# A change to a kernel

A Trainium2 kernel in raw Bass. Each change is traced through the code before it is run; then its result is given, and at the end why.

## The inputs

From the reference program:

~~~python
kernel_name = 'mk_decoder_preln_d2_seqx_r4_066f32'
~~~

The reference program's inputs, by name, type and shape:

~~~text
x: float32 [2, 512, 256]
ctx_1024: float32 [2, 1024, 256]
mask_Bx1x1xS2_if1: int32 [2, 1, 1, 1024]
L0_attn_norm_w: float32 [256]
L0_attn_r_w1: float32 [32, 256]
L0_attn_r_b1: float32 [32]
L0_attn_r_w2: float32 [3, 32]
L0_attn_r_b2: float32 [3]
L0_attn_in_proj_w: float32 [1160, 256]
L0_attn_conv_w: float32 [640, 4]
L0_attn_conv_b: float32 [640]
L0_attn_dt_bias: float32 [8]
L0_attn_A_log: float32 [8]
L0_attn_D_param: float32 [8]
L0_attn_gnorm_w: float32 [512]
L0_attn_out_proj_w: float32 [256, 512]
L0_xattn_wq: float32 [256, 256]
L0_xattn_bq: float32 [256]
L0_xattn_wk: float32 [256, 256]
L0_xattn_bk: float32 [256]
L0_xattn_wv: float32 [256, 256]
L0_xattn_bv: float32 [256]
L0_xattn_wo: float32 [256, 256]
L0_xattn_bo: float32 [256]
L0_ffn_w_router: float32 [256, 8]
L0_ffn_b_router: float32 [8]
L0_ffn_w1: float32 [8, 256, 512]
L0_ffn_b1: float32 [8, 512]
L0_ffn_w2: float32 [8, 512, 256]
L0_ffn_b2: float32 [8, 256]
L1_attn_proj_q: float32 [8, 256, 128]
L1_attn_proj_k: float32 [256, 128]
L1_attn_proj_v: float32 [256, 128]
L1_attn_proj_o: float32 [8, 256, 128]
L1_xattn_Wq: float32 [256, 256]
L1_xattn_Wkv: float32 [32, 256]
L1_xattn_Wc: float32 [256, 256]
L1_ffn_Wr: float32 [8, 256]
L1_ffn_W1: float32 [8, 256, 1024]
L1_ffn_b1: float32 [8, 1024]
L1_ffn_Wo: float32 [1024, 256]
L1_ffn_bo: float32 [256]
L1_ffn_gamma: float32 [256]
L1_ffn_beta: float32 [256]
~~~

## The kernel

This version passes the check below. Parts that the changes do not touch are left out, as marked.

~~~python
from contextlib import ExitStack
import concourse.bass as bass
from concourse import mybir
ALU = mybir.AluOpType
ACT = mybir.ActivationFunctionType
AX = mybir.AxisListType
F32 = mybir.dt.float32
BF16 = mybir.dt.bfloat16
I32 = mybir.dt.int32
U32 = mybir.dt.uint32
U16 = mybir.dt.uint16
P = 128
B, S, D = 2, 512, 256
T = B * S
NT = T // P
TB = S // P
AREA = 16384
EARLY = 8488
KD = D // P
BANK = 512
class Chain:
    def __init__(self, eng, sem):
        self.eng, self.sem, self.n = eng, sem, 0
    def link(self, ins):
        self.n += 1
        ins.then_inc(self.sem, 1)
        self.eng.wait_ge(self.sem, self.n)
# ... lines 28 to 55 left out
    def __init__(self, sh, sem):
        self.sh = sh
        self.st6_ready, self.var_ready, self.eps_added, self.rstd_ready = (
            sem("next_" + n) for n in ("st6_ready", "var_ready", "eps_added", "rstd_ready"))
# ... lines 60 to 67 left out
    def gpsimd(self, pool):
        inverse_deviations_gpsimd(pool, self.sh.mhalf, self.sh.mv, self.sh.rstd, self.LN_EPS,
                                  self.var_ready, self.eps_added, self.rstd_ready)
def transposes_tensor(pe, PS, XN, ident, ready, per_batch, done, loaded=None):
# ... lines 72 to 84 left out
    def __init__(self, whole):
        self.whole, self.used = whole, 0
    def take(self, shape, dt=F32):
# ... lines 88 to 102 left out
        self.F = 512 if self.first else 1024
# ... lines 104 to 107 left out
        self.A = A
        self.loaded = ctx.enter_context(nc.semaphore(self.pre + "weights_loaded"))
        self.loads = (2 if self.first else 1) * self.EXP
# ... lines 111 to 113 left out
        F = self.F
# ... lines 115 to 120 left out
    def __init__(self, nc):
        self.nc, self.held = nc, []
    def enter_context(self, semaphore):
        handle = semaphore.__enter__()
        self.held.append((semaphore, handle))
        return handle
# ... lines 127 to 130 left out
        for lo, hi in zip(starts, ends):
            self.nc.all_engine_barrier(sems_to_clear=range(lo, hi))
        for semaphore, _ in self.held:
            semaphore.__exit__(None, None, None)
def mamba_stage(nc, ctx, sh, A):
    HEADS, HD, DI, DS, TAPS = 8, 64, 512, 64, 4
# ... lines 137 to 143 left out
    PS, X, XN, XT, ident, identb = sh.PS, sh.X, sh.XN, sh.XT, sh.ident, sh.identb
    stage = ExitStack()
    mhalf = sh.mhalf
    def sb(name, shape, dt=F32):
        return stage.enter_context(nc.sbuf_tensor("m_" + name, shape, dt))
    def sem(name):
        return ctx.enter_context(nc.semaphore("m_" + name))
# ... lines 151 to 175 left out
    ab, sp, dt, dA, La, R1, wend, expLa, dec, dw = (
        sb(n, [P, NT, HEADS]) for n in ("ab", "sp", "dt", "dA", "La", "R1", "wend", "expLa", "dec", "dw"))
# ... lines 178 to 186 left out
    E, W = ([area.take([P, HEADS, P]) for n in range(2)] for name in "EW")
# ... lines 188 to 191 left out
        sem(n) for n in ("set_done", "var_ready", "eps_added", "rstd_ready", "normed"))
    xT_done, xT_ready, masks_made = sem("xT_done"), sem("xT_ready"), sem("masks_made")
    hid_mm, hid_ready, hidB_ready, lg_mm, lg_ready, pr_exp, pr_ready = (
        sem(n) for n in ("hid_mm", "hid_ready", "hidB_ready", "lg_mm", "lg_ready", "pr_exp", "pr_ready"))
    dt_mm, dt_taken, dtT_mm, sp_ready, negA_ready, dA_ready = (
        sem(n) for n in ("dt_mm", "dt_taken", "dtT_mm", "sp_ready", "negA_ready", "dA_ready"))
    nwc_in, dev_ready = sem("nwc_in"), sem("dev_ready")
    la_mm, wend_ready, ltok_ready, lp_mm, lp_ready, dl_ready, dec_ready, dw_ready, dr_ready = (
        sem(n) for n in ("la_mm", "wend_ready", "ltok_ready", "lp_mm", "lp_ready", "dl_ready", "dec_ready",
                         "dw_ready", "dr_ready"))
    proj_done, proj_taken, conv_ready, silu_ready = (
        sem(n) for n in ("proj_done", "proj_taken", "conv_ready", "silu_ready"))
    bg_mm, bg_ready = sem("bg_mm"), sem("bg_ready")
    xh_mm, xd_ready, xt_copied, xds_ready, xhd_ready = (
        sem(n) for n in ("xh_mm", "xd_ready", "xt_copied", "xds_ready", "xhd_ready"))
    d_mm, e_ready, w_ready, y_mm, y_ready, yg_ready = (
        sem(n) for n in ("d_mm", "e_ready", "w_ready", "y_mm", "y_ready", "yg_ready"))
    i_mm, t1_ready, t1_sum, st_mm, sd_ready, st_ready = (
        sem(n) for n in ("i_mm", "t1_ready", "t1_sum", "st_mm", "sd_ready", "st_ready"))
# ... lines 211 to 761 left out
HEADS, HD = 16, 16
GH = 4
NG = HEADS // GH
UNITS = B * NG
# ... lines 766 to 792 stand in the diff
        self.MT = sb("MT", [P, TB, GH, MW], BF16)
# ... lines 794 to 800 stand in the diff
                             "st_done", "exp_done", "av_done", "o_copied", "oT_done", "o_normed", "rc_ready"))
        self.m_final, self.mt_set, self.q_upper_ready = sem("m_final"), sem("mt_set"), sem("q_upper_ready")
    def ahead(self, u, kt):
        n = (u + 1) * self.C + kt + 1
        return divmod(n, self.C) if n < UNITS * self.C else (None, None)
    def sync(self, sp, load, between):
        for u in range(2):
            load(u, u)
        between()
        for u in range(2, UNITS):
            if u >= 3:
                sp.wait_ge(self.av_done, (u - 2) * self.KT)
            load(u, u % 3)
    def tensor(self, pe, between=None, meanwhile=None, prologue=None, during=None, before_maxima=None):
        PS, KT, C = self.PS, self.KT, self.C
        def scores(u, c, j):
# ... lines 817 to 827 stand in the diff
            if kt == 0:
                half = GH // 2
# ... lines 830 to 837 stand in the diff
                if u > 0:
# ... lines 839 to 845 stand in the diff
        def maxima_transposes(u):
            pe.wait_ge(self.m_ready, u + 1)
            if u >= 2:
                pe.wait_ge(self.o_normed, u - 1)
            for qt in range(TB):
                last = pe.transpose(PS[:, 7, :].bitcast(BF16)[:, qt * P:(qt + 1) * P],
                                    self.MT[:, qt, :, :].rearrange("p j c -> p (j c)"), self.identb[:, :])
            last.then_inc(self.mT_done, 1)
        def output_transposes(u):
            pe.wait_ge(self.o_copied, u + 1)
            if u + 1 < UNITS:
                pe.wait_ge(self.q_ready, (u + 2) * GH // 2)
                pe.wait_ge(self.q_upper_ready, (u + 2) * GH // 2)
# ... lines 859 to 893 left out
        for u in range(UNITS):
            step(u)
        values(UNITS - 1, KT - 1)
        output_transposes(UNITS - 1)
    def set_ones(self, dve):
# ... lines 899 to 905 stand in the diff
            for j in range(GH):
                n = (u * C + c) * GH + j
                dve.wait_ge(self.s_done, n + 1)
                dve.tensor_reduce(self.mx[:, qt, j, half:half + 1], PS[:, n % MB, :], AX.X,
                                  ALU.max).then_inc(self.max_done, 1)
        def negated(u):
            dve.wait_ge(self.max_done, (u + 1) * (GH * C))
# ... lines 913 to 923 left out
            dve.scalar_tensor_tensor(out=self.MT[:, :, :, 1], in0=self.m[:, :, :], scalar=-1.0,
                                     in1=self.MT[:, :, :, 0], op0=ALU.mult,
                                     op1=ALU.subtract).then_inc(self.m_ready, 1)
# ... lines 927 to 933 stand in the diff
            src = PS[:, 7, :].rearrange("p (t j c) -> p t j c", t=TB, j=GH)
            dve.wait_ge(self.oT_done, u + 1)
            dve.reciprocal(self.rc[:, :, :], src[:, :, :, HD]).then_inc(self.rc_ready, 1)
# ... lines 937 to 942 left out
        def step(u):
            for kt in range(KT):
# ... lines 945 to 947 left out
                    if c == C - 1:
                        negated(v)
                if kt == KT - 1 and u + 1 < UNITS:
# ... lines 951 to 956 stand in the diff
                prologue(dve, c)
        negated(0)
        maxima(1, 0)
        if between:
            between()
# ... lines 962 to 964 left out
        meanwhile()
        normalise(UNITS - 1)
    def scalar(self, act, during=None):
        PS, KT = self.PS, self.KT
# ... lines 969 to 975 stand in the diff
            act.wait_ge(self.av_done, (u + 1) * KT)
            if u > 0:
                act.wait_ge(self.oT_done, u)
            act.activation(self.Oraw[:, :], PS[:, 6, :], ACT.Copy).then_inc(self.o_copied, 1)
        def step(u):
            for kt in range(KT):
                n = u * KT + kt
                for j in range(GH):
                    x = n * GH + j
                    act.wait_ge(self.st_done, x + 1)
                    if n >= 2 and j == 0:
                        act.wait_ge(self.av_done, n - 1)
# ... lines 988 to 991 left out
                if during:
                    during(act, u, kt)
                if kt == KT - 1 and u + 1 < UNITS:
                    tails(u + 1)
        tails(0)
# ... lines 997 to 1053 stand in the diff
        self.following = NextStatistics(sh, sem)
        self.at, self.sh, self.w, self.w_in, self.w_loads = at, sh, w, w_in, w_loads
        self.o_placed, self.oT_done, self.oT_ready, self.out_mm, self.out_taken = (
            sem("po_" + n) for n in ("o_placed", "oT_done", "oT_ready", "out_mm", "out_taken"))
# ... lines 1058 to 1085 left out
    def tensor(self, pe):
        self.transposes(pe, 1)
        self.project(pe, range(TB, NT))
    def vector(self, dve, b):
        sh = self.sh
        dve.wait_ge(self.at.o_normed, (b + 1) * NG)
        if self.biased is not None:
            dve.wait_ge(self.biased, 1)
        dve.tensor_copy(sh.XN[:, b * TB:(b + 1) * TB, :].rearrange("p t (g c) -> p g t c", g=NG),
                        self.at.Otok[:, b * NG:(b + 1) * NG, :, :]).then_inc(self.o_placed, 1)
# ... lines 1096 to 1103 left out
class Norm:
    def __init__(self, nc, ctx, sh, name):
        self.sh, self.xn_loaded = sh, None
        self.xn_ready, self.xT_done, self.xT_ready = (
            ctx.enter_context(nc.semaphore(name + n)) for n in ("xn_ready", "xT_done", "xT_ready"))
    def vector(self, dve):
        normalise_vector(dve, self.sh.X, self.sh.XN, self.sh.mv, self.sh.rstd, None, self.xn_ready)
    def tensor(self, pe):
        transposes_tensor(pe, self.sh.PS, self.sh.XN, self.sh.ident, self.xn_ready, 1, self.xT_done, self.xn_loaded)
    def scalar(self, act):
        for g in range(KD * B):
            b, k = divmod(g, KD)
            act.wait_ge(self.xT_done, g + 1)
            act.activation(self.sh.XT[:, k, b * S:(b + 1) * S], self.sh.PS[:, g, :], ACT.Copy).then_inc(self.xT_ready, 1)
class EarlyKeys:
    NK = 1024
    RING = (6, 5, 3, 4, 7)
    FIRST = 2
    def __init__(self, nc, ctx, sh, A):
        def sem(n):
            return ctx.enter_context(nc.semaphore("keys_" + n))
        early = Area(sh.early)
        self.PS, self.A = sh.PS, A
        self.ctxT = early.take([P, KD, B * self.NK])
        self.wq, self.wk, self.wv = (early.take([P, KD, D]) for _ in range(3))
# ... lines 1129 to 1137 left out
        A, NK = self.A, self.NK
# ... lines 1139 to 1147 left out
    def chunk(self, pe, n, bank):
        b, m, half = n // 4, n // 2 % 2, n % 2
        c0 = b * self.NK + half * BANK
        for k in range(KD):
            last = pe.matmul(bank, self.wk[:, k, m * P:(m + 1) * P], self.ctxT[:, k, c0:c0 + BANK],
                             start=(k == 0), stop=(k == KD - 1))
        last.then_inc(self.mm, 1)
# ... lines 1155 to 1159 left out
KEY_SLOTS = ((0, 3, 5), (1, 4), (2,))
QUERY_SLOTS = ((0, 1, 2), (3, 4), (5,))
def cross_stage(nc, ctx, sh, A):
    NK = 1024
    PS, X, XN, XT, keys = sh.PS, sh.X, sh.XN, sh.XT, sh.keys
    stage = ExitStack()
    def sb(name, shape, dt=F32):
        return stage.enter_context(nc.sbuf_tensor("c_" + name, shape, dt))
    def sem(name):
        return ctx.enter_context(nc.semaphore("c_" + name))
    area = Area(sh.area)
    KT = NK // P
    wo, bo = sb("wo", [P, KD, D]), sb("bo", [P, D])
    VB = sb("VB", [P, UNITS, KT, GH, VW])
    loads = 1 + sum(map(len, KEY_SLOTS)) + 1 + sum(map(len, QUERY_SLOTS))
    at = Attention(nc, ctx, stage, PS, "c_a", NK, GH, sh.ident, sh.identb, loads)
    at.V = VB
    ctxT, ind, wq, wv, bq, bk = keys.ctxT, keys.mask, keys.wq, keys.wv, keys.bq, keys.bk
    bvc, bvo = area.take([P, KD, P]), area.take([P, D])
    ktail = area.take([TAIL_ROWS, B, NK], BF16)
    KP = [area.take([P, B, KD, NK], BF16) for _ in range(3)]
    QP = [area.take([P, KD, T], BF16) for _ in range(3)]
    F, R = ([area.take([P, BANK]) for _ in range(4)] for _ in "FR")
# ... lines 1183 to 1185 left out
    xn_ready, xT_done, xT_ready = sem("xn_ready"), sem("xT_done"), sem("xT_ready")
    wo_in, tails_set, v_ones = sem("wo_in"), sem("tails_set"), sem("v_ones")
    q_mm, v_mm, bo_mm = sem("q_mm"), sem("v_mm"), sem("bo_mm")
    k_taken, q0_taken, a_taken = sem("k_taken"), sem("q0_taken"), sem("a_taken")
    p0_ready, p1_ready, p2_ready, r_ready = sem("p0_ready"), sem("p1_ready"), sem("p2_ready"), sem("r_ready")
    far_r_ready, far_p2_ready, xb_ready = sem("far_r_ready"), sem("far_p2_ready"), sem("xb_ready")
# ... lines 1192 to 1215 left out
        b, kt = divmod(t, KT)
# ... lines 1217 to 1222 left out
    projection = OutputProjection(at, sh, sem, wo, wo_in, 3, xb_ready)
# ... lines 1224 to 1226 left out
            def tails(u):
                sp.dma_start(at.Qs[u % 3][TAIL:ROWS, :, :].rearrange("r h n -> r (h n)").bitcast(U16),
                             A["q_tail"]).then_inc(at.loaded[u % 3], 16)
                sp.wait_ge(tails_set, u // NG + 1)
                sp.dma_start(at.Ks[u % 3][TAIL:ROWS, :, :], ktail[:, u // NG, :].unsqueeze(1)
                             .to_broadcast([TAIL_ROWS, GH, NK])).then_inc(at.loaded[u % 3], 16)
# ... lines 1233 to 1237 left out
            def query_part(u, p):
                b, g = divmod(u, NG)
                src = QP[p][g % 2 * 64:g % 2 * 64 + 64, g // 2, b * S:(b + 1) * S]
                for slot in QUERY_SLOTS[p]:
                    sp.dma_start(at.Qs[u % 3][slot * HD:(slot + 1) * HD, :, :], src).then_inc(at.loaded[u % 3], 16)
# ... lines 1243 to 1268 left out
            def last_part(i):
                pool.wait_ge(p1_ready, len(near) + i + 1)
                pool.tensor_tensor(part(*far[i], 2), R[i % 4], part(*far[i], 1), ALU.subtract).then_inc(far_p2_ready, 1)
# ... lines 1272 to 1295 left out
            def take_keys(n, f):
                b, m, half = n // 4, n // 2 % 2, n % 2
                dve.wait_ge(keys.mm, n + 1)
                dve.scalar_tensor_tensor(out=f, in0=bank("k", n), scalar=bk[:, m:m + 1],
                                         in1=ind[:, b, half * BANK:(half + 1) * BANK], op0=ALU.add,
                                         op1=ALU.mult).then_inc(k_taken, 1)
# ... lines 1302 to 1323 left out
            def prologue(dve, c):
                for n in {0: (5,), 2: (6,), 3: (7,)}.get(c, ()):
                    take_far_keys(n)
# ... lines 1327 to 1335 left out
            def first_part(c, f):
                act.activation(part(*c, 0), f, ACT.Copy).then_inc(p0_ready, 1)
# ... lines 1338 to 1347 left out
            def take_queries(n):
                i = far.index(("q", n))
                if i >= 4:
                    act.wait_ge(far_r_ready, i - 3)
                act.wait_ge(q_mm, n + 1)
                act.activation(F[i % 4], bank("q", n), ACT.Identity, bias=bq[:, n % KD:n % KD + 1]).then_inc(a_taken, 1)
# ... lines 1354 to 1429 left out
            def make_queries(n):
                dst = ring("q", n)
                b, m = divmod(n, KD)
                pe.wait_ge(xT_ready, KD * (b + 1))
                for k in range(KD):
                    last = pe.matmul(dst, wq[:, k, m * P:(m + 1) * P], XT[:, k, b * S:(b + 1) * S],
                                     start=(k == 0), stop=(k == KD - 1))
                last.then_inc(q_mm, 1)
# ... lines 1438 to 1486 left out
def shared_kv_stage(nc, ctx, sh, A):
    H, DK = 8, 128
# ... lines 1489 to 1498 left out
    PS, X, XN, XT = sh.PS, sh.X, sh.XN, sh.XT
    stage = ExitStack()
    def sb(name, shape, dt=F32):
        return stage.enter_context(nc.sbuf_tensor("s_" + name, shape, dt))
    def sem(name):
        return ctx.enter_context(nc.semaphore("s_" + name))
    nm = Norm(nc, ctx, sh, "s_n")
    nm.xn_loaded = sh.xn_back
    following = NextStatistics(sh, sem)
    wq, wo = sb("wq", [P, H, KD, DK]), sb("wo", [P, H, D])
    wk, wv = sb("wk", [P, KD, DK]), sb("wv", [P, KD, DK])
    KTr, V = sb("KT", [P, T]), sb("V", [P, NT, DK])
# ... lines 1511 to 1518 left out
    kv_mm, k_ready, v_ready = sem("kv_mm"), sem("k_ready"), sem("v_ready")
    q_mm, q_ready = sem("q_mm"), sem("q_ready")
    s_mm, mx_ready, nmx_ready, p_ready, rs_ready, pn_ready, t_mm, pt_ready = (
        sem(n) for n in ("s_mm", "mx_ready", "nmx_ready", "p_ready", "rs_ready", "pn_ready", "t_mm", "pt_ready"))
    o_mm, o_ready, y_mm, y_taken = sem("o_mm"), sem("o_ready"), sem("y_mm"), sem("y_taken")
    with stage, nc.Block() as block:
# ... lines 1525 to 1620 left out
        def _(pe):
# ... lines 1622 to 1688 left out
            for g in range(STEPS):
                n, qt = divmod(g, TB)
# ... lines 1691 to 1702 left out
class Context:
    def __init__(self, nc, ctx, A):
        def sb(n, shape):
            return ctx.enter_context(nc.sbuf_tensor("ctx_" + n, shape, F32))
        NK = A["h_ctxT"].shape[2]
# ... lines 1708 to 1711 left out
        self.rows = nc.dram_tensor("ctx_rows", [NK, 2 * HD], F32, kind="Internal").ap()
        self.loaded, self.mm, self.ready, self.stored = (
            ctx.enter_context(nc.semaphore("ctx_" + n)) for n in ("loaded", "mm", "ready", "stored"))
        self.A = A
    def load(self, sp):
        sp.dma_start(self.w[:, :, :], self.A["h_wkv"]).then_inc(self.loaded, 16)
        sp.dma_start(self.ctxT[:, :, :], self.A["h_ctxT"]).then_inc(self.loaded, 16)
    def tensor(self, pe, bank):
        pe.wait_ge(self.loaded, 32)
        for t in range(self.NKT):
            for k in range(KD):
                last = pe.matmul(bank[:, t * 2 * HD:(t + 1) * 2 * HD], self.ctxT[:, k, t * P:(t + 1) * P],
                                 self.w[:, k, :], start=(k == 0), stop=(k == KD - 1), skip_group_check=True)
        last.then_inc(self.mm, 1)
    def vector(self, dve, bank):
        dve.wait_ge(self.mm, 1)
        dve.tensor_copy(self.kv[:, :, :], bank.rearrange("p (t c) -> p t c", t=self.NKT)).then_inc(self.ready, 1)
    def store(self, sp):
        sp.wait_ge(self.ready, 1)
        sp.dma_start(self.rows.rearrange("(t p) c -> p t c", p=P), self.kv[:, :, :]).then_inc(self.stored, 16)
def hard_cross_stage(nc, ctx, sh, A):
    NK = 1024
    PS, X, XN, XT = sh.PS, sh.X, sh.XN, sh.XT
    stage = ExitStack()
    def sb(name, shape, dt=F32):
        return stage.enter_context(nc.sbuf_tensor("h_" + name, shape, dt))
# ... lines 1738 to 1880 stand in the diff
                if i >= 2:
                    pe.wait_ge(idx_ready, i - 1)
# ... lines 1883 to 1907 stand in the diff
    def __init__(self, nc, ctx, stage, PS, pre, bank):
        def sb(n, shape, dt=F32):
            return stage.enter_context(nc.sbuf_tensor(pre + n, shape, dt))
        def sem(n):
            return ctx.enter_context(nc.semaphore(pre + n))
        W = self.W
        self.bank = PS[:, bank, :]
# ... lines 1915 to 1921 left out
        self.R = sb("R", [P, NT, P], BF16)
        self.V = sb("V", [P, NT, 2, W], BF16)
        self.d, self.src = sb("d", [P, W]), sb("src", [P, W], U32)
        self.V_ready, self.R_ready, self.mm, self.src_ready = (sem(n) for n in ("V_ready", "R_ready", "mm", "src_ready"))
    def vector(self, dve, c, slotf):
        W = self.W
# ... lines 1928 to 1931 left out
        c.link(dve.scalar_tensor_tensor(out=self.r[:, :], in0=self.tile1[:, :], scalar=-float(P), in1=slotf[:, :],
                                        op0=ALU.mult, op1=ALU.add))
# ... lines 1934 to 1940 left out
        dve.tensor_scalar(self.V[:, :, 0, :], self.TH[:, :, :], self.rowid, None, ALU.mult).then_inc(self.V_ready, 1)
        dve.tensor_tensor(self.V[:, :, 1, :], self.TH[:, :, :], self.next_tile.unsqueeze(2).to_broadcast(wide),
                          ALU.mult).then_inc(self.V_ready, 1)
    def tensor(self, pe):
        pe.wait_ge(self.V_ready, 2)
        for i in range(NT):
            pe.wait_ge(self.R_ready, i // TB + 1)
            last = pe.matmul(self.bank[:, 0:2 * self.W], self.R[:, i, :], self.V[:, i, :, :].rearrange("p a w -> p (a w)"),
                             start=(i == 0), stop=(i == NT - 1))
        last.then_inc(self.mm, 1)
    def vector_sources(self, dve, c):
        W = self.W
        dve.wait_ge(self.mm, 1)
        c.link(dve.tensor_copy(self.d[:, :], self.bank[:, 0:W]))
        c.link(dve.scalar_tensor_tensor(out=self.d[:, :], in0=self.bank[:, W:2 * W], scalar=float(P), in1=self.d[:, :],
                                        op0=ALU.mult, op1=ALU.add))
        dve.tensor_scalar(self.src[:, :], self.d[:, :], -float(P), 0.0, ALU.add, ALU.max).then_inc(self.src_ready, 1)
def experts0_stage(nc, ctx, sh, A):
    sh.context = Context(nc, sh.held, A)
    weights = sh.weights[0]
    EXP, F, KF = weights.EXP, weights.F, weights.KF
    TILES = SLOT_TILES
    RING = 3
    PS, X, XN, XT = sh.PS, sh.X, sh.XN, sh.XT
    stage = ExitStack()
    def sb(name, shape, dt=F32):
        return stage.enter_context(nc.sbuf_tensor("e_" + name, shape, dt))
    def sem(name):
        return ctx.enter_context(nc.semaphore("e_" + name))
    nm = Norm(nc, ctx, sh, "e_n")
# ... lines 1971 to 1979 left out
    top, first_of = sb("top", [P, NT]), sb("first_of", [P, NT])
# ... lines 1981 to 1983 left out
    parts = [sb(f"prob{n}", [P, NT], BF16) for n in range(3)]
# ... lines 1985 to 1998 left out
    XB = [sb(f"XB{n}", [P, D]) for n in range(2)]
# ... lines 2000 to 2004 left out
        sem(n) for n in ("const_in", "small_in", "b_in", "ones_set", "trib_made"))
    own, lg_mm, oh_ready, lg_ready, ex_ready, rank_mm, ext_ready = (
        sem(n) for n in ("own", "lg_mm", "oh_ready", "lg_ready", "ex_ready", "rank_mm", "ext_ready"))
    rows_stored, dest_ready, vp_ready, prob_mm, prob_ready = (
        sem(n) for n in ("rows_stored", "dest_ready", "vp_ready", "prob_mm", "prob_ready"))
    xsT_mm, xsT_ready, w1_mm, h_sum, hT_mm, hT_ready, w2_mm = (
        sem(n) for n in ("xsT_mm", "xsT_ready", "w1_mm", "h_sum", "hT_mm", "hT_ready", "w2_mm"))
    xb_ready, z_ready, st_ready, var_ready, eps_added, rstd_ready, out_ready = (
        sem(n) for n in ("xb_ready", "z_ready", "st_ready", "var_ready", "eps_added", "rstd_ready", "out_ready"))
# ... lines 2014 to 2264 left out
def experts1_stage(nc, ctx, sh, A):
    sh.held.close()
    weights = sh.weights[1]
    EXP, F, KF = weights.EXP, weights.F, weights.KF
# ... lines 2269 to 2272 left out
    PS, X, XN, XT = sh.PS, sh.X, sh.XN, sh.XT
    SR = sh.XX[:, :].rearrange("p (t c) -> p t c", t=NT)
    stage = ExitStack()
    def sb(name, shape, dt=F32):
        return stage.enter_context(nc.sbuf_tensor("g_" + name, shape, dt))
    def sem(name):
        return ctx.enter_context(nc.semaphore("g_" + name))
    nm = Norm(nc, ctx, sh, "g_n")
# ... lines 2281 to 2290 left out
    top, first_of = sb("top", [P, NT]), sb("first_of", [P, NT])
# ... lines 2292 to 2300 left out
    at_e, lo, hi, here = sb("at_e", [P, 16, EXP]), sb("lo", [P, 16]), sb("hi", [P, 16]), sb("here", [P, 16])
# ... lines 2302 to 2620 left out
def layouts(np, I):
# ... lines 2622 to 2627 left out
    def rows(v):
# ... lines 2629 to 2650 left out
    A["m_dtb"], A["m_Alog"] = I["L0_attn_dt_bias"][:, None], rows(I["L0_attn_A_log"])
    A["m_D"] = rows(np.repeat(I["L0_attn_D_param"], 64))
    A["m_gw"] = cols(I["L0_attn_gnorm_w"])
    A["m_win"] = ktile(I["L0_attn_in_proj_w"].T)
# ... lines 2655 to 2661 stand in the diff
        A["c_w" + n] = ktile(I["L0_xattn_w" + n].T)
    for n in ("c_wq", "c_wk"):
        A[n] = dim_major(A[n])
    A["c_bq"], A["c_bk"] = cols(dim_major(I["L0_xattn_bq"])), cols(dim_major(I["L0_xattn_bk"]))
    A["c_bv"] = np.repeat(cols(I["L0_xattn_bv"])[:, :, None], P, 2)
# ... lines 2667 to 2697 left out
def constants(nc, ctx, sh, A):
    sh.const_in = ctx.enter_context(nc.semaphore("const_in"))
    sh.x_in = [ctx.enter_context(nc.semaphore(f"x_in{b}")) for b in range(B)]
    mhalf_set = ctx.enter_context(nc.semaphore("mhalf_set"))
# ... lines 2702 to 2711 left out
def decoder(nc, A, out, stages=None):
    ctx = ExitStack()
    with ctx:
# ... lines 2715 to 2718 left out
        sh.XT = ctx.enter_context(nc.sbuf_tensor("XT", [P, KD, T], F32))
# ... lines 2720 to 2722 left out
        sh.ident = ctx.enter_context(nc.sbuf_tensor("ident", [P, P], F32))
        sh.identb = ctx.enter_context(nc.sbuf_tensor("identb", [P, P], BF16))
        sh.area = ctx.enter_context(nc.sbuf_tensor("area", [P, AREA], F32))
# ... lines 2726 to 2753 left out
~~~

## The check

Each version is built for the chip and then run in the instruction-level simulator with its race detector on. The run must end, and the outputs must be finite and agree with the reference within bounds. A version can fail by a data race, a semaphore race, a deadlock, NaN or inf, wrong values, a read of memory that it has not written, or a refusal by the build. The simulator fills memory that was never written with NaN and refuses most reads of bytes that still belong to an earlier tile.

## Change 1, to the kernel above

~~~diff
--- before.py
+++ after.py
@@ -766,27 +766,22 @@
 VW = HD + 1
 MW = 32
 NBLK = 6
-K_ROWS = (2, 1, 0)
-Q_ROWS = (0, 1, 2, 0)
-K_RUNS = (0, HD, 2 * HD)
-Q_RUNS = (0, 0, 3 * HD)
-STACK_RUNS = (0, 3 * HD, 5 * HD, NBLK * HD + 3)
 TAIL = NBLK * HD
 TAIL_ROWS = 3
 ROWS = TAIL + TAIL_ROWS
-K_DRAM, Q_DRAM = len(K_ROWS) * HD + TAIL_ROWS, len(Q_ROWS) * HD + TAIL_ROWS
 MASKED = 2.0 ** 32
 MB, XB = 3, 3
 class Attention:
-    def __init__(self, nc, ctx, stage, PS, name, NK, KH, ident, identb, loads):
+    def __init__(self, nc, ctx, stage, PS, name, NK, KH, ident, identb, loads, NQ=3, NKB=3):
         def sb(n, shape, dt=F32):
             return stage.enter_context(nc.sbuf_tensor(name + n, shape, dt))
         def sem(n):
             return ctx.enter_context(nc.semaphore(name + n))
         self.PS, self.ident, self.identb, self.loads = PS, ident, identb, loads
         self.NK, self.KT, self.C, self.KH = NK, NK // P, TB * NK // BANK, KH
-        self.Qs = [sb(f"Qs{n}", [ROWS, GH, S], BF16) for n in range(3)]
-        self.Ks = [sb(f"Ks{n}", [ROWS, KH, NK], BF16) for n in range(3)]
+        self.Qs = [sb(f"Qs{n}", [ROWS, GH, S], BF16) for n in range(NQ)]
+        self.Ks = [sb(f"Ks{n}", [ROWS, KH, NK], BF16) for n in range(NKB)]
+        self.NQ, self.key_buffer, self.value_unit, self.wait_keys = NQ, lambda u: u % NKB, lambda u: u, None
         self.E = [sb(f"E{n}", [P, GH, S]) for n in range(2)]
         self.mx = sb("mx", [P, TB, GH, 2])
         self.m = sb("m", [P, TB, GH])
@@ -794,7 +789,7 @@
         self.Oraw = sb("Oraw", [P, S])
         self.rc = sb("rc", [P, TB, GH])
         self.Otok = sb("Otok", [P, UNITS, TB, GH * HD])
-        self.loaded = [sem(f"loaded{n}") for n in range(3)]
+        self.loaded = [sem(f"loaded{n}") for n in range(NQ)]
         (self.s_done, self.max_done, self.m_ready, self.mT_done, self.q_ready,
          self.st_done, self.exp_done, self.av_done, self.o_copied, self.oT_done, self.o_normed, self.rc_ready) = (
             sem(n) for n in ("s_done", "max_done", "m_ready", "mT_done", "q_ready",
@@ -817,11 +812,13 @@
             n = (u * C + c) * GH + j
             qt, half = divmod(c, C // TB)
             if c == 0 and j == 0:
-                pe.wait_ge(self.loaded[u % 3], (u // 3 + 1) * (16 * self.loads))
+                pe.wait_ge(self.loaded[u % self.NQ], (u // self.NQ + 1) * (16 * self.loads))
+                if self.wait_keys:
+                    self.wait_keys(pe, u)
             if n >= MB:
                 pe.wait_ge(self.max_done, n - MB + 1)
-            pe.matmul(PS[:, n % MB, :], self.Qs[u % 3][:, j, qt * P:(qt + 1) * P],
-                      self.Ks[u % 3][:, j % self.KH, half * BANK:(half + 1) * BANK],
+            pe.matmul(PS[:, n % MB, :], self.Qs[u % self.NQ][:, j, qt * P:(qt + 1) * P],
+                      self.Ks[self.key_buffer(u)][:, j % self.KH, half * BANK:(half + 1) * BANK],
                       start=True, stop=True).then_inc(self.s_done, 1)
         def transposed_scores(u, kt, j):
             n = (u * KT + kt) * GH + j
@@ -830,8 +827,8 @@
                 pe.wait_ge(self.q_ready if j < half else self.q_upper_ready, u * half + j % half + 1)
             if n >= XB:
                 pe.wait_ge(self.exp_done, n - XB + 1)
-            pe.matmul(PS[:, MB + n % XB, :], self.Ks[u % 3][:, j % self.KH, kt * P:(kt + 1) * P],
-                      self.Qs[u % 3][:, j, :], start=True, stop=True).then_inc(self.st_done, 1)
+            pe.matmul(PS[:, MB + n % XB, :], self.Ks[self.key_buffer(u)][:, j % self.KH, kt * P:(kt + 1) * P],
+                      self.Qs[u % self.NQ][:, j, :], start=True, stop=True).then_inc(self.st_done, 1)
         def values(u, kt):
             if kt == 0:
                 self.wait_values(pe, u // NG)
@@ -839,7 +836,7 @@
                     pe.wait_ge(self.o_copied, u)
             pe.wait_ge(self.exp_done, (u * KT + kt + 1) * GH)
             for j in range(GH):
-                last = pe.matmul(PS[32 * j:32 * j + VW, 6, :], self.V[:, u, kt, j % self.KH, :],
+                last = pe.matmul(PS[32 * j:32 * j + VW, 6, :], self.V[:, self.value_unit(u), kt, j % self.KH, :],
                                  self.E[kt % 2][:, j, :], start=(kt == 0), stop=(kt == KT - 1),
                                  skip_group_check=True)
             last.then_inc(self.av_done, 1)
@@ -899,7 +896,7 @@
         dve.memset(self.MT[:, :, :, :], 0.0).then_inc(self.mt_set, 1)
         dve.wait_ge(self.mt_set, 1)
         dve.memset(self.MT[:, :, :, 2], 1.0).then_inc(self.mt_set, 1)
-    def vector(self, dve, between=None, meanwhile=None, prologue=None):
+    def vector(self, dve, between=None, meanwhile=None, prologue=None, during=None):
         PS, C, KT = self.PS, self.C, self.KT
         def maxima(u, c):
             qt, half = divmod(c, C // TB)
@@ -927,7 +924,7 @@
         def upper_tails(u):
             dve.wait_ge(self.mT_done, u + 1)
             for j in range(GH // 2, GH):
-                dve.tensor_copy(self.Qs[u % 3][TAIL:ROWS, j, :],
+                dve.tensor_copy(self.Qs[u % self.NQ][TAIL:ROWS, j, :],
                                 PS[32 * j:32 * j + TAIL_ROWS, 7, :].bitcast(BF16)[:, 0:S]
                                 ).then_inc(self.q_upper_ready, 1)
         def normalise(u):
@@ -951,6 +948,8 @@
                     upper_tails(u + 1)
                 if kt == 2 and u > 0:
                     normalise(u - 1)
+                if during:
+                    during(dve, u, kt)
         for c in range(C):
             maxima(0, c)
             if prologue:
@@ -969,7 +968,7 @@
         def tails(u):
             act.wait_ge(self.mT_done, u + 1)
             for j in range(GH // 2):
-                act.activation(self.Qs[u % 3][TAIL:ROWS, j, :],
+                act.activation(self.Qs[u % self.NQ][TAIL:ROWS, j, :],
                                PS[32 * j:32 * j + TAIL_ROWS, 7, :].bitcast(BF16)[:, 0:S],
                                ACT.Copy).then_inc(self.q_ready, 1)
         def copy_output(u):
@@ -997,57 +996,6 @@
         for u in range(UNITS):
             step(u)
         copy_output(UNITS - 1)
-class Splitter:
-    def __init__(self, nc, ctx, space, name, dst, rows, n):
-        self.F, self.R = [space[:, i, :] for i in range(2)], [space[:, 2 + i, :] for i in range(2)]
-        self.dst, self.rows, self.n = dst, rows, n
-        self.f_ready, self.p0_ready, self.r_ready, self.p1_ready, self.p2_ready = (
-            ctx.enter_context(nc.semaphore(f"{name}{s}"))
-            for s in ("f_ready", "p0_ready", "r_ready", "p1_ready", "p2_ready"))
-    def buffer(self, dve, n):
-        if n >= 2:
-            dve.wait_ge(self.r_ready, n - 1)
-        return self.F[n % 2][0:self.rows[n]]
-    def scalar(self, act, lo, hi):
-        for n in range(lo, hi + 1):
-            if n < hi:
-                act.wait_ge(self.f_ready, n + 1)
-                act.activation(self.dst(n, 0), self.F[n % 2][0:self.rows[n]], ACT.Copy).then_inc(self.p0_ready, 1)
-            if n > lo:
-                act.wait_ge(self.r_ready, n)
-                act.activation(self.dst(n - 1, 1), self.R[(n - 1) % 2][0:self.rows[n - 1]],
-                               ACT.Copy).then_inc(self.p1_ready, 1)
-    def rest(self, dve, n):
-        f, r = self.F[n % 2][0:self.rows[n]], self.R[n % 2][0:self.rows[n]]
-        dve.wait_ge(self.p0_ready, n + 1)
-        if n >= 2:
-            dve.wait_ge(self.p2_ready, n - 1)
-        dve.tensor_tensor(r, f, self.dst(n, 0), ALU.subtract).then_inc(self.r_ready, 1)
-    def gpsimd(self, pool, lo, hi):
-        for n in range(lo, hi):
-            r = self.R[n % 2][0:self.rows[n]]
-            pool.wait_ge(self.p1_ready, n + 1)
-            pool.tensor_tensor(self.dst(n, 2), r, self.dst(n, 1), ALU.subtract).then_inc(self.p2_ready, 1)
-K_STORES, Q_STORES = 2 * len(K_ROWS), 2 * len(Q_ROWS)
-def store_query_tails(sp, A, q_stack, done):
-    sp.dma_start(q_stack[:, Q_DRAM - TAIL_ROWS:, :, :].rearrange("u r h n -> r u (h n)").bitcast(U16),
-                 A["q_tail"].unsqueeze(1).to_broadcast([TAIL_ROWS, UNITS, GH * S])).then_inc(done, 16)
-def store_parts(sp, stack, order, parts, b, done):
-    groups = NG // KD
-    for slot, part in enumerate(order):
-        for g in range(groups):
-            dst = stack[b * NG:(b + 1) * NG, slot * HD:(slot + 1) * HD, :, :]
-            dst = dst.rearrange("(m g) d h n -> g (d h) m n", m=KD)[g]
-            src = parts(part)[g * GH * HD:(g + 1) * GH * HD, :, :]
-            sp.dma_start(dst, src).then_inc(done, 16)
-def load_unit(sp, at, q_stack, k_stack):
-    def load(u, buf):
-        for dst, src, runs in ((at.Ks[buf], k_stack, K_RUNS), (at.Qs[buf], q_stack, Q_RUNS)):
-            for r, row in enumerate(runs):
-                lo, hi = STACK_RUNS[r], STACK_RUNS[r + 1]
-                sp.dma_start(dst[lo:hi, :, :], src[bass.ds(u, 1), row:row + hi - lo, :, :]
-                             .rearrange("u r h n -> r (u h) n")).then_inc(at.loaded[buf], 16)
-    return load
 class OutputProjection:
     def __init__(self, at, sh, sem, w, w_in, w_loads, biased=None):
         self.biased = biased
@@ -1738,143 +1686,183 @@
     def sem(name):
         return ctx.enter_context(nc.semaphore("h_" + name))
     nm = Norm(nc, ctx, sh, "h_n")
-    wc = sb("wc", [P, KD, D])
-    VB = sb("VB", [P, UNITS, TB, 1, VW])
-    at = Attention(nc, ctx, stage, PS, "h_a", S, 1, sh.ident, sh.identb, 6)
-    at.V = VB
+    wq, wc = sb("wq", [P, KD, D]), sb("wc", [P, KD, D])
+    V = sb("V", [P, B, TB, 1, VW])
+    NQ = 4
+    loads = 1 + sum(map(len, QUERY_SLOTS))
+    at = Attention(nc, ctx, stage, PS, "h_a", S, 1, sh.ident, sh.identb, loads, NQ, B)
+    at.V, at.value_unit, at.key_buffer = V, lambda u: u // NG, lambda u: u // NG
     ctxT = sh.context.ctxT
-    wq = sb("wq", [P, KD, D])
     QF = sb("QF", [P, KD, T])
     QP = [sb(f"QP{n}", [P, KD, T], BF16) for n in range(3)]
-    KP = [sb(f"KP{n}", [HD, B, S], BF16) for n in range(3)]
+    R = [at.E[1][:, n, :] for n in range(KD * B)]
     top = sb("top", [P, NT, 8])
     idx = sb("idx", [P, NT, 8], U32)
     row = sb("row", [P, NT], U32)
     GM = sb("GM", [P, NT, 2 * HD])
-    q_stack = nc.dram_tensor("h_q_stack", [UNITS, Q_DRAM, GH, S], BF16, kind="Internal").ap()
-    k_stack = nc.dram_tensor("h_k_stack", [UNITS, K_DRAM, 1, S], BF16, kind="Internal").ap()
+    KR = sb("KR", [P, NT, HD])
+    KS = sb("KS", [P, NT, ROWS + 1], BF16)
     w_in, wc_in = sem("w_in"), sem("wc_in")
-    qf_mm, qf_ready = sem("qf_mm"), sem("qf_ready")
+    q_mm, qf_ready = sem("q_mm"), sem("qf_ready")
+    p0_ready, r_ready, p1_ready, p2_ready = (sem(n) for n in ("p0_ready", "r_ready", "p1_ready", "p2_ready"))
+    far_r_ready, far_p2_ready = sem("far_r_ready"), sem("far_p2_ready")
     sc_mm, top_ready, idx_ready, row_ready = (sem(n) for n in ("sc_mm", "top_ready", "idx_ready", "row_ready"))
-    kT_mm, v_ones, v_ready = (sem(n) for n in ("kT_mm", "v_ones", "v_ready"))
-    tail_stored = sem("tail_stored")
-    k_stored = [sem(f"k_stored{b}") for b in range(B)]
-    q_stored = [sem(f"q_stored{b}") for b in range(B)]
+    ends_set, ks_own, ks_ready, kT_mm, k_ready, v_ready = (
+        sem(n) for n in ("ends_set", "ks_own", "ks_ready", "kT_mm", "k_ready", "v_ready"))
     found = [sem(f"found{b}") for b in range(B)]
     NQC = B * KD
     at.wait_values = lambda pe, b: pe.wait_ge(v_ready, b + 1)
-    def dst(n, part):
-        if n < NQC:
-            b, m = divmod(n, KD)
-            return QP[part][:, m, b * S:(b + 1) * S]
-        return KP[part][:, n - NQC, :]
-    LATER = 2
-    spl = Splitter(nc, ctx, at.E[1][:, :, :], "h_s", dst, [P] * NQC + [HD] * B, NQC + B)
     projection = OutputProjection(at, sh, sem, wc, wc_in, 1)
+    def chunk(n):
+        b, m = divmod(n, KD)
+        return slice(None), m, slice(b * S, (b + 1) * S)
+    def query_bank(n):
+        return PS[:, (4, 5, 0, 1)[n], :]
+    def score_banks(i):
+        return PS[:, 4 + 2 * (i % 2):6 + 2 * (i % 2), :]
+    def key_bank(b):
+        return PS[0:ROWS, (3, 7)[b], :].bitcast(BF16)[:, 0:S]
     with stage, nc.Block() as block:
         @block.sync
         def _(sp):
             sp.dma_start(wq[:, :, :], A["h_wq"]).then_inc(w_in, 16)
             sp.dma_start(wc[:, :, :], A["h_wc"]).then_inc(wc_in, 16)
-            store_query_tails(sp, A, q_stack, tail_stored)
-            def spread(rows, src):
-                units = rows[:, :, 0, :].rearrange("u r n -> r u n")
-                return units, src.unsqueeze(1).to_broadcast([src.shape[0], rows.shape[0], S])
-            d, src = spread(k_stack[:, K_DRAM - TAIL_ROWS:, :, :], A["h_k_tail"])
-            sp.dma_start(d.bitcast(U16), src).then_inc(tail_stored, 16)
-            for b in range(B):
-                sp.wait_ge(spl.p2_ready, (b + 1) * KD)
-                store_parts(sp, q_stack, Q_ROWS, lambda part: QP[part][:, :, b * S:(b + 1) * S], b, q_stored[b])
-            def store_k(b):
-                sp.wait_ge(spl.p2_ready, NQC + b + 1)
-                for slot, part in enumerate(K_ROWS):
-                    d, src = spread(k_stack[b * NG:(b + 1) * NG, slot * HD:(slot + 1) * HD, :, :], KP[part][:, b, :])
-                    sp.dma_start(d, src).then_inc(k_stored[b], 16)
-            def rest():
-                store_k(1)
-                sp.wait_ge(k_stored[1], 16 * len(K_ROWS))
-                sp.wait_ge(q_stored[1], 16 * Q_STORES)
-                sp.wait_ge(v_ready, B)
-            store_k(0)
-            sp.wait_ge(tail_stored, 16 * 2)
-            sp.wait_ge(k_stored[0], 16 * len(K_ROWS))
-            sp.wait_ge(q_stored[0], 16 * Q_STORES)
-            sp.wait_ge(v_ready, 1)
-            at.sync(sp, load_unit(sp, at, q_stack, k_stack), rest)
+            def tails(u):
+                sp.dma_start(at.Qs[u % NQ][TAIL:ROWS, :, :].rearrange("r h n -> r (h n)").bitcast(U16),
+                             A["q_tail"]).then_inc(at.loaded[u % NQ], 16)
+            def query_part(u, p):
+                b, g = divmod(u, NG)
+                src = QP[p][g % 2 * 64:g % 2 * 64 + 64, g // 2, b * S:(b + 1) * S]
+                for slot in QUERY_SLOTS[p]:
+                    sp.dma_start(at.Qs[u % NQ][slot * HD:(slot + 1) * HD, :, :], src).then_inc(at.loaded[u % NQ], 16)
+            for u in range(NQ):
+                tails(u)
+            for u in range(UNITS):
+                n = u // 2
+                if u >= NQ:
+                    sp.wait_ge(at.av_done, (u - NQ + 1) * at.KT)
+                    tails(u)
+                for p in range(3):
+                    if n == 0:
+                        sp.wait_ge((p0_ready, p1_ready, p2_ready)[p], 1)
+                    else:
+                        sp.wait_ge(far_p2_ready, n)
+                    query_part(u, p)
         @block.gpsimd
         def _(pool):
-            pool.memset(VB[:, :, :, :, :], 1.0).then_inc(v_ones, 1)
-            spl.gpsimd(pool, 0, NQC)
+            pool.memset(V[:, :, :, :, HD:VW], 1.0).then_inc(ends_set, 1)
+            pool.memset(KS[:, :, TAIL:TAIL + 2], 1.0).then_inc(ends_set, 1)
+            pool.memset(KS[:, :, TAIL + 2:ROWS + 1], 0.0).then_inc(ends_set, 1)
             pool.wait_ge(sh.context.stored, 16)
+            def rest(n):
+                pool.wait_ge(p0_ready, n + 1)
+                pool.tensor_tensor(R[n], QF[chunk(n)], QP[0][chunk(n)], ALU.subtract).then_inc(far_r_ready, 1)
+            def last_part(n):
+                pool.wait_ge(p1_ready, n + 1)
+                pool.tensor_tensor(QP[2][chunk(n)], R[n], QP[1][chunk(n)], ALU.subtract).then_inc(far_p2_ready, 1)
             def find(b):
                 for i in range(b * TB, (b + 1) * TB):
                     pool.wait_ge(row_ready, i + 1)
                     pool.indirect_dma_start(out=GM[:, i, :], out_offset=None, in_=sh.context.rows,
                                             in_offset=bass.IndirectOffsetOnAxis(ap=row[:, i:i + 1], axis=0),
                                             ).then_inc(found[b], 16)
+            rest(1)
+            last_part(1)
             find(0)
-            spl.gpsimd(pool, NQC, NQC + 1)
+            for n in (2, 3):
+                rest(n)
+            for n in (2, 3):
+                last_part(n)
             find(1)
-            spl.gpsimd(pool, NQC + 1, NQC + 2)
             projection.following.gpsimd(pool)
         @block.vector
         def _(dve):
             nm.vector(dve)
-            for n in range(NQC):
-                dve.wait_ge(qf_mm, n + 1)
-                dve.tensor_copy(spl.buffer(dve, n), PS[:, 4 + n, :]).then_inc(spl.f_ready, 1)
-                if n > 0:
-                    spl.rest(dve, n - 1)
-            spl.rest(dve, NQC - 1)
+            dve.wait_ge(p0_ready, 1)
+            dve.tensor_tensor(R[0], QF[chunk(0)], QP[0][chunk(0)], ALU.subtract).then_inc(r_ready, 1)
+            dve.wait_ge(p1_ready, 1)
+            dve.tensor_tensor(QP[2][chunk(0)], R[0], QP[1][chunk(0)], ALU.subtract).then_inc(p2_ready, 1)
+            at.set_ones(dve)
+            own = Chain(dve, ks_own)
             def best(i):
-                b = i // TB
-                bank = 2 * (i % 2)
                 dve.wait_ge(sc_mm, i + 1)
-                dve.max(top[:, i, :], PS[:, bank:bank + 2, :]).then_inc(top_ready, 1)
+                dve.max(top[:, i, :], score_banks(i)).then_inc(top_ready, 1)
                 dve.wait_ge(top_ready, i + 1)
                 dve.max_index(idx[:, i, :], top[:, i, :],
-                              PS[:, bank:bank + 2, :].rearrange("p h n -> p (h n)")).then_inc(idx_ready, 1)
+                              score_banks(i).rearrange("p h n -> p (h n)")).then_inc(idx_ready, 1)
                 dve.wait_ge(idx_ready, i + 1)
-                dve.tensor_scalar(row[:, i:i + 1], idx[:, i, 0:1], float(b * NK), None, ALU.add).then_inc(row_ready, 1)
+                dve.tensor_scalar(row[:, i:i + 1], idx[:, i, 0:1], float(i // TB * NK), None, ALU.add).then_inc(row_ready, 1)
             def take_found(b):
-                dve.wait_ge(kT_mm, b + 1)
-                dve.tensor_copy(spl.buffer(dve, NQC + b), PS[0:HD, 7, :]).then_inc(spl.f_ready, 1)
-                for g in range(NG):
-                    last = dve.tensor_copy(VB[:, b * NG + g, :, 0, 0:HD], GM[:, b * TB:(b + 1) * TB, HD:2 * HD])
-                last.then_inc(v_ready, 1)
-                spl.rest(dve, NQC + b)
-            for i in range(TB + LATER):
+                i = slice(b * TB, (b + 1) * TB)
+                k = KS[:, i, :]
+                dve.wait_ge(found[b], 16 * TB)
+                dve.wait_ge(ends_set, 3)
+                own.link(dve.tensor_copy(k[:, :, 0:HD], GM[:, i, 0:HD]))
+                own.link(dve.tensor_tensor(KR[:, i, :], GM[:, i, 0:HD], k[:, :, 0:HD], ALU.subtract))
+                own.link(dve.tensor_copy(k[:, :, HD:2 * HD], KR[:, i, :]))
+                dve.tensor_tensor(k[:, :, 2 * HD:3 * HD], KR[:, i, :], k[:, :, HD:2 * HD], ALU.subtract).then_inc(ks_ready, 1)
+                dve.tensor_copy(k[:, :, 3 * HD:5 * HD], k[:, :, 0:2 * HD]).then_inc(ks_ready, 1)
+                dve.tensor_copy(k[:, :, 5 * HD:6 * HD], k[:, :, 0:HD]).then_inc(ks_ready, 1)
+                dve.tensor_copy(V[:, b, :, 0, 0:HD], GM[:, i, HD:2 * HD]).then_inc(v_ready, 1)
+            for i in range(TB):
                 best(i)
-            dve.wait_ge(v_ones, 1)
             take_found(0)
-            for i in range(TB + LATER, NT):
-                best(i)
-            at.set_ones(dve)
-            at.vector(dve, between=lambda: take_found(1), meanwhile=lambda: projection.vector(dve, 0))
+            best(TB)
+            def prologue(dve, c):
+                if c < TB - 1:
+                    best(TB + 1 + c)
+            def during(dve, u, kt):
+                if (u, kt) == (0, 1):
+                    take_found(1)
+            at.vector(dve, meanwhile=lambda: projection.vector(dve, 0), prologue=prologue, during=during)
             projection.vector(dve, 1)
         @block.scalar
         def _(act):
             nm.scalar(act)
-            for n in range(NQC):
-                b, m = divmod(n, KD)
-                act.wait_ge(spl.f_ready, n + 1)
-                act.activation(QF[:, m, b * S:(b + 1) * S], spl.F[n % 2], ACT.Copy).then_inc(qf_ready, 1)
-                spl.scalar(act, n, n + 1)
-            spl.scalar(act, NQC, NQC + 1)
-            spl.scalar(act, NQC + 1, NQC + 2)
-            act.wait_ge(spl.p2_ready, NQC + B)
-            at.scalar(act)
+            def take_queries(n):
+                act.wait_ge(q_mm, n + 1)
+                act.activation(QF[chunk(n)], query_bank(n), ACT.Copy).then_inc(qf_ready, 1)
+            def first_part(n):
+                act.wait_ge(qf_ready, n + 1)
+                act.activation(QP[0][chunk(n)], QF[chunk(n)], ACT.Copy).then_inc(p0_ready, 1)
+            def second_part(n):
+                if n == 0:
+                    act.wait_ge(r_ready, 1)
+                else:
+                    act.wait_ge(far_r_ready, n)
+                act.activation(QP[1][chunk(n)], R[n], ACT.Copy).then_inc(p1_ready, 1)
+            def take_keys(b):
+                act.wait_ge(kT_mm, b + 1)
+                act.activation(at.Ks[b][:, 0, :], key_bank(b), ACT.Copy).then_inc(k_ready, 1)
+            for n in range(KD):
+                take_queries(n)
+            for n in range(KD):
+                first_part(n)
+            for n in range(KD):
+                second_part(n)
+            for n in range(KD, NQC):
+                take_queries(n)
+            for n in range(KD, NQC):
+                first_part(n)
+            take_keys(0)
+            for n in range(KD, NQC):
+                second_part(n)
+            def during(act, u, kt):
+                if (u, kt) == (0, 2):
+                    take_keys(1)
+            act.wait_ge(far_p2_ready, NQC - 1)
+            at.scalar(act, during=during)
         @block.tensor
         def _(pe):
             nm.tensor(pe)
             pe.wait_ge(w_in, 16)
-            pe.wait_ge(nm.xT_ready, KD * B)
-            for n in range(NQC):
+            def make_queries(n):
                 b, m = divmod(n, KD)
+                pe.wait_ge(nm.xT_ready, KD * (b + 1))
                 for k in range(KD):
-                    last = pe.matmul(PS[:, 4 + n, :], wq[:, k, m * P:(m + 1) * P], XT[:, k, b * S:(b + 1) * S],
+                    last = pe.matmul(query_bank(n), wq[:, k, m * P:(m + 1) * P], XT[:, k, b * S:(b + 1) * S],
                                      start=(k == 0), stop=(k == KD - 1))
-                last.then_inc(qf_mm, 1)
+                last.then_inc(q_mm, 1)
             def context_scores(i):
                 b = i // TB
                 pe.wait_ge(qf_ready, KD * (b + 1))
@@ -1883,25 +1871,43 @@
                 for half in range(2):
                     for k in range(KD):
                         c0 = b * NK + half * BANK
-                        last = pe.matmul(PS[:, 2 * (i % 2) + half, :], QF[:, k, i * P:(i + 1) * P],
+                        last = pe.matmul(score_banks(i)[:, half, :], QF[:, k, i * P:(i + 1) * P],
                                          ctxT[:, k, c0:c0 + BANK], start=(k == 0), stop=(k == KD - 1))
                 last.then_inc(sc_mm, 1)
             def found_keys(b):
-                pe.wait_ge(found[b], 16 * TB)
-                pe.wait_ge(spl.f_ready, NQC + b)
+                pe.wait_ge(ks_ready, 3 * (b + 1))
                 for i in range(TB):
-                    last = pe.transpose(PS[0:HD, 7, i * P:(i + 1) * P], GM[:, b * TB + i, 0:HD], sh.ident[:, :])
+                    last = pe.transpose(key_bank(b)[:, i * P:(i + 1) * P], KS[:, b * TB + i, 0:ROWS], sh.identb[:, :])
                 last.then_inc(kT_mm, 1)
-            for i in range(TB + LATER):
+            for n in range(KD):
+                make_queries(n)
+            for i in range(TB):
                 context_scores(i)
+            pe.wait_ge(nm.xT_ready, KD * B)
+            for n in range(KD, NQC):
+                make_queries(n)
+            context_scores(TB)
             found_keys(0)
-            for i in range(TB + LATER, NT):
-                context_scores(i)
-            pe.wait_ge(idx_ready, NT)
+            pe.wait_ge(qf_ready, NQC)
+            def prologue(pe, c):
+                if c < TB - 1:
+                    context_scores(TB + 1 + c)
             def between():
-                found_keys(1)
-                pe.wait_ge(spl.f_ready, NQC + B)
-            at.tensor(pe, between=between, meanwhile=projection.tensor_meanwhile)
+                pe.wait_ge(idx_ready, NT)
+            def during(pe, u, kt):
+                if (u, kt) == (0, 1):
+                    pe.wait_ge(at.q_ready, GH // 2)
+                    pe.wait_ge(at.q_upper_ready, GH // 2)
+                    found_keys(1)
+            def keys_out(pe, u):
+                if u == 0:
+                    pe.wait_ge(k_ready, B)
+            def wait_keys(pe, u):
+                if u % NG == 0:
+                    pe.wait_ge(k_ready, u // NG + 1)
+            at.wait_keys = wait_keys
+            at.tensor(pe, between=between, meanwhile=projection.tensor_meanwhile, prologue=prologue, during=during,
+                      before_maxima=keys_out)
             projection.tensor(pe)
 class SlotInverse:
     W = 16
@@ -2655,7 +2661,6 @@
     A["m_wout"] = ktile(I["L0_attn_out_proj_w"].T)
     one = 0x3F80
     A["q_tail"] = np.repeat(np.array([[0], [0], [one]], np.uint16), GH * S, 1)
-    A["h_k_tail"] = np.repeat(np.array([[one], [one], [0]], np.uint16), S, 1)
     A["ctxT"] = I["ctx_1024"].transpose(2, 0, 1).reshape(KD, P, -1).transpose(1, 0, 2)
     A["mask"] = I["mask_Bx1x1xS2_if1"].reshape(B, -1)
     for n in ("q", "k", "v", "o"):
~~~

### Trace

1. The hunks, in order.
 - Constants: `K_ROWS`, `Q_ROWS`, the run tables and `K_DRAM`/`Q_DRAM` go.
 - `Attention` gains `NQ`, `NKB`, `key_buffer`, `value_unit`, `wait_keys`; `loaded` has NQ semaphores.
 - `scores`, `transposed_scores`, `values`, `upper_tails` and `tails` index through them; `vector` gains `during`.
 - `Splitter`, the stack stores and `load_unit` go.
 - `hard_cross_stage`: NQ=4 query buffers, 2 key buffers, `V` per batch, splits in `R = at.E[1]`, new banks for queries (4,5,0,1), scores (4-5, 6-7) and keys (3,7). `KS` is transposed into `Ks`, and query parts go by DMA from SBUF to SBUF.
 - `layouts`: `h_k_tail` goes.

2. Do defaults keep the cross stage unchanged? NQ=3 and NKB=3 give `u % 3`, the identity `value_unit` and no `wait_keys`. Its printed DMA code uses KEY_SLOTS and QUERY_SLOTS, none of the removed names.

3. Space per partition: one more Qs is +4096, one fewer Ks -1024, VB 2176 to V 544 is -1632, KP is -6144, KR +512 and KS +1600. Net -2592 bytes, so no growth.

4. Does the layout still multiply the right parts? K slots written are 0:k0, 1:k1, 2:k2, 3-4:k0,k1, 5:k0, which is KEY_SLOTS ((0,3,5),(1,4),(2,)). Q slots are p0 in 0-2, p1 in 3-4, p2 in 5. The tail rows of KS are 1,1,0, equal to the removed `h_k_tail`. The old store flattened source rows as `(d h)`, g by g; the new 64-row slice into `[16, 4, 512]` walks d then h too. Unit u maps to chunk u//2: u=2 is b=0, g=2, m=1, chunk 1; u=7 is b=1, m=1, chunk 3. Correct.

5. The query split. Chunk 0: `first_part(0)`, DVE R[0], `second_part(0)` after `r_ready` 1, DVE QP[2], `p2_ready`. Chunks 1-3: pool `rest(n)` after `p0_ready` n+1, act after `far_r_ready` n, pool `last_part(n)` after `p1_ready` n+1. Pool increments run 1,2,3, and `far_p2_ready >= n` implies parts 0 and 1 of chunk n through the chain.

6. Could an attention exp overwrite R in E[1] too early? E[1] is first written at n=1. Act waits `far_p2_ready` 3, covering chunks 1-3. Chunk 0 is read by DVE under `p2_ready`; sync waits `p2_ready` 1 before unit 0's last DMA, `loaded[0]` reaches 112 only then, PE waits on it, and `st_done` leads to act. Ordered.

7. Qs counts: 1 tail plus 6 slots is 7 DMAs, 112, matching `16 * self.loads`. Unit 4 reuses buffer 0 after `av_done` 4, unit 7 buffer 3 after 16. Unit u-4's `av_done` follows its exps, hence its transposed scores, hence its tail writes. The earlier wait for 112 has passed before new increments, so no increment is shared.

8. PSUM before attention. Norm transposes use banks 0-3. `make_queries(0,1)` use 4,5 after `xT_ready` 2. `context_scores(0)` takes 4,5 after `qf_ready` 2; i=1 takes 6,7; i=2 waits `idx_ready` 1, i=3 waits 2. Queries 2 and 3 take banks 0,1 after `xT_ready` 4. `context_scores(4)` waits `idx_ready` 3 and `qf_ready` 4. `found_keys(0)` writes bank 3, drained by `xT_ready` 4. Scores of unit 0 use banks 0-2 after `qf_ready` 4 and `k_ready` 1, so the key read of bank 3 precedes the first transposed score there.

9. Prologue: c=0,1,2 give i=5 (6,7), 6 (4,5), 7 (6,7), each waiting `idx_ready` i-1. DVE's `best(7)` precedes `negated(0)`, and it waits for its own max_index, so `m_ready` 1 follows the last read of banks 4-7; `between` waits `idx_ready` 8 besides.

10. `found_keys(1)` writes bank 7 at (0,1). Its previous content, maxima of unit 0, is read by act and DVE; the waits `q_ready` 2 and `q_upper_ready` 2 cover both. Act reads it in `take_keys(1)` at (0,2). The next writer is `maxima_transposes(1)`, for which `keys_out` waits `k_ready` 2 when its argument is 0. The call site of `before_maxima` is in omitted lines, so whether it passes the current unit rests there. Unit 1's last maxima is ahead index n=4+2+1=7, that is kt=2, so the wait falls after (0,1), which fits.

11. Deadlock up to attention? Act runs first and second parts of chunks 0,1; pool runs rest(1), last_part(1), then `find(0)`, needing `row_ready` 4 from best(0..3). Those need PE context scores, needing `qf_ready` 2 and, for i=2 and i=3, `idx_ready` 1 and 2. DVE then takes found(0), PE transposes, act `take_keys(0)`, then `second_part(2,3)`, which frees pool's last parts and `find(1)`. No cycle.

12. Deadlock inside unit 0? DVE's `take_found(1)` at kt=1 follows maxima of unit 1, c=1 and 2; PE must have issued those scores before its `during` at (0,1) blocks on `ks_ready` 6. The order in PE's step is not printed. Act's `take_keys(1)` needs `kT_mm` 2 only, after the exps of kt=2.

13. KS handling: pool sets the tails and V's ones and DVE waits `ends_set` 3, so PE's read after `ks_ready` 3(b+1) covers bytes 0:ROWS. The DVE chain links copy, subtract, copy before the last subtract and the copies of finished slots. `v_ready` covers V, ones included.

14. Legality: the bf16 transpose of [128, 99] by `identb` writes bf16 on 99 partitions, 128 elements per run, each starting on a 256-byte multiple. The Trainium skill states that a 2-byte transpose writes in 4-byte pairs, and even aligned runs land correctly; each run is even. No GpSimd operand is in PSUM, as the skill requires since GpSimd cannot touch PSUM. ACT reads bf16 PSUM at aligned addresses.

15. Weighing: nothing printed breaks. The riskiest new access is `found_keys(1)` in bank 7 amid attention; it is closed before by `pe.wait_ge(at.q_upper_ready, GH // 2)` with its twin, and after by `pe.wait_ge(k_ready, B)`. What remains is the hidden placement of `during` and `before_maxima` in PE's step, so the forecast is a pass with some reserve.

Verdict before the run: it passes the check (chance of passing: 80 in 100).

### Result

The version passed the check. It also gave the right result on a Trainium2 chip.

## Why change 1 passed

A near version failed with a data race:

~~~text
RaceCondition: Single-core race (core 0)
WRITE(h_aE1) without proper synchronization with prior op READ(h_aE1) which is Pool instruction #255, but this WRITE is only synchronized with Pool instructions through #254.
Prior Instruction I-9074 :  PL TensorTensor wait:S[h_p1_ready]>=3 out=[dt.bfloat16@h_QP2_set+512:[[2048, 128], [1, 512]]] in=[dt.float32@h_aE1_set+1024:[[2048, 128], [1, 512]], dt.bfloat16@h_QP1_set+512:[[2048, 128], [1, 512]]] op=AluOpType.subtract  update:S[h_far_p2_ready]++1
[cut]
~~~

From that version to this one:

~~~diff
--- before.py
+++ after.py
@@ -1851,4 +1851,5 @@
                 if (u, kt) == (0, 2):
                     take_keys(1)
+            act.wait_ge(far_p2_ready, NQC - 1)
             at.scalar(act, during=during)
         @block.tensor
~~~

The place that could most easily have broken is the reuse of `at.E[1]`. `R = [at.E[1][:, n, :] for n in range(KD * B)]` holds the query remainders, and attention's exps later write E[1], first at n=1 of unit 0. Pool reads R[1], R[2] and R[3] in `last_part`. `act.wait_ge(far_p2_ready, NQC - 1)` waits for 3, the count of all three reads, before `at.scalar`.

The near version lacks only that line. Its message names the read: QP2+512 is chunk 2, h_aE1+1024 is R[2], and `wait:S[h_p1_ready]>=3` fits `last_part(2)`. Act's last wait on Pool is then `far_r_ready` 3 in `second_part(3)`, which covers `rest(3)`. Pool's order is rest(2), rest(3), last_part(2), so "only synchronized with Pool instructions through #254" fits `rest(3)` as #254 (likely; the message does not print it). Unit 0's query loads wait only for chunk 0, so no path through sync and PE covers `last_part(2)`.

Chunk 0's DVE read is ordered by another path: `p2_ready` 1, `loaded[0]` 112, the scores, then `st_done`.

The deciding rule is that a write needs a wait covering every earlier read of those bytes on another engine. It comes from the message and the code.

The trace in hindsight. The forecast was right. Step 6 decided it: it asked whether an exp could overwrite R in E[1], closed chunks 1-3 with the wait for 3, and found the separate path for chunk 0. Step 15 ranked bank 7 as riskier; the near run shows E[1] was a live risk.
Step 2 is false at "Its printed DMA code uses KEY_SLOTS": the printed lines use that name only in its definition and in `loads`; the key loads are left out.
Steps 10 and 12 rested on the unprinted order inside PE's step. The pass settles that this order neither deadlocks nor races in the simulator, and the chip run gave the right result.

To carry over. When a change lends an attention buffer to an earlier split as scratch, check that the engine which next writes it waits for the last reader on each other engine, since a wait on an intermediate step (`far_r_ready`) does not cover reads issued after it.
